# A change to a kernel

A Trainium2 kernel in raw Bass. Each change is traced through the code before it is run; then its result is given, and at the end why.

## The inputs

From the reference program:

~~~python
kernel_name = 'mk_decoder_postln_d2_seqx_r4_80c7e3'
~~~

The reference program's inputs, by name, type and shape:

~~~text
x: float32 [8, 256, 256]
ctx_1024: float32 [8, 120, 256]
L0_attn_kernel: float32 [3, 16, 256, 64]
L0_attn_WO: float32 [1, 1024, 256]
L0_xattn_Wq: float32 [256, 256]
L0_xattn_bq: float32 [256]
L0_xattn_Wk: float32 [256, 256]
L0_xattn_bk: float32 [256]
L0_xattn_Wv: float32 [256, 256]
L0_xattn_bv: float32 [256]
L0_xattn_Wo: float32 [256, 256]
L0_xattn_bo: float32 [256]
L0_ffn_w_gate: float32 [1024, 256]
L0_ffn_w_up: float32 [1024, 256]
L0_ffn_w_down: float32 [256, 1024]
L1_attn_ln1_g: float32 [256]
L1_attn_ln1_b: float32 [256]
L1_attn_ln2_g: float32 [256]
L1_attn_ln2_b: float32 [256]
L1_attn_Wq: float32 [256, 256]
L1_attn_bq: float32 [256]
L1_attn_Wk: float32 [256, 256]
L1_attn_bk: float32 [256]
L1_attn_Wv: float32 [256, 256]
L1_attn_bv: float32 [256]
L1_attn_Wi: float32 [256, 1]
L1_attn_bi: float32 [1]
L1_attn_Wf: float32 [256, 1]
L1_attn_bf: float32 [1]
L1_attn_Wo: float32 [256, 256]
L1_attn_bo: float32 [256]
L1_attn_W1: float32 [256, 768]
L1_attn_b1: float32 [768]
L1_attn_W2: float32 [768, 256]
L1_attn_b2: float32 [256]
L1_xattn_Wq: float32 [256, 256]
L1_xattn_bq: float32 [256]
L1_xattn_Wk1: float32 [256, 256]
L1_xattn_bk1: float32 [256]
L1_xattn_Wk2: float32 [256, 256]
L1_xattn_bk2: float32 [256]
L1_xattn_Wv1: float32 [256, 256]
L1_xattn_bv1: float32 [256]
L1_xattn_Wv2: float32 [256, 256]
L1_xattn_bv2: float32 [256]
L1_xattn_Wo: float32 [256, 256]
L1_xattn_bo: float32 [256]
L1_xattn_g0: float32 [256]
L1_xattn_beta0: float32 [256]
L1_xattn_g1: float32 [256]
L1_xattn_beta1: float32 [256]
L1_ffn_cn_w1: float32 [256, 256]
L1_ffn_cn_b1: float32 [256]
L1_ffn_cn_w2: float32 [256, 128]
L1_ffn_cn_b2: float32 [128]
L1_ffn_cn_w3: float32 [128, 64]
L1_ffn_cn_b3: float32 [64]
L1_ffn_cn_w4: float32 [64, 1]
L1_ffn_cn_b4: float32 [1]
L1_ffn_gc_w1: float32 [256, 128]
L1_ffn_gc_b1: float32 [128]
L1_ffn_gc_w2: float32 [128, 64]
L1_ffn_gc_b2: float32 [64]
L1_ffn_gc_w3: float32 [64, 1]
L1_ffn_gc_b3: float32 [1]
L1_ffn_adaptive_range: float32 [1]
~~~

## The kernel

This version passes the check below. Parts that the changes do not touch are left out, as marked.

~~~python
from contextlib import ExitStack
import concourse.bass as bass
from concourse import mybir
ALU = mybir.AluOpType
ACT = mybir.ActivationFunctionType
AX = mybir.AxisListType
F32 = mybir.dt.float32
BF16 = mybir.dt.bfloat16
P = 128
EPS = 1e-5
MAGIC = 12582912.0
COL_NAMES = ["L0_xattn_bq", "L0_xattn_bk", "L1_attn_ln1_g", "L1_attn_ln1_b", "L1_attn_ln2_g",
# ... lines 13 to 19 left out
    def __init__(self, sem, per, before=0, stride=1):
        self.sem, self.per, self.before, self.stride = sem, per, before, stride
    def rises(self, k):
        return self.before + self.stride * (k - 1) + 1
def first_pass(it):
    return isinstance(it, int) and it == 0
def wait(engine, signal, it, k):
    if signal.rises(k) > 0:
        engine.wait_ge(signal.sem, it * signal.per + signal.rises(k))
# ... lines 29 to 31 left out
def decoder(nc, I, out):
    x, ctx_in = I["x"], I["ctx_1024"]
    B, S, D = x.shape
# ... lines 35 to 37 left out
    KD = D // P
    NB = 2
    NI = B // NB
    T = NB * S // P
    TS = S // P
    N = NB * S
    J = H * DH0 // P
# ... lines 45 to 49 left out
    G3 = I["L1_ffn_cn_w3"].shape[1]
    CYCLES = 3
    NC = NB * M
    W0 = 1.0 / (DH0 * DH0 * H)
    with ExitStack() as es:
        def sb(name, shape, dt=F32):
            return es.enter_context(nc.sbuf_tensor(name, shape, dt))
        def signal(name, per=1):
            return Signal(es.enter_context(nc.semaphore(name)), per)
# ... lines 59 to 65 left out
        def bank(n):
            return PS[:, n, :]
# ... lines 68 to 79 left out
        def view(room, first, parts, shape, dt=F32):
            n = 1
            for d in shape:
                n *= d
            words = n if dt == F32 else n // 2
            flat = room[0:parts, first:first + words]
            flat = flat if dt == F32 else flat.bitcast(dt)
            names = ["abcde"[i] for i in range(len(shape))]
            return flat.rearrange("p (%s) -> p %s" % (" ".join(names), " ".join(names)),
                                  **dict(zip(names[1:], shape[1:])))
        wq0 = sb("wq0", [P, KD, H * DH0])
        wk0 = sb("wk0", [P, KD, H * DH0])
        wv0 = sb("wv0", [P, KD, H * DH0])
        wo0 = sb("wo0", [P, J, D])
# ... lines 94 to 103 left out
        n_w1 = view(late, 7168, P, [KD, D])
        n_w2 = view(late, 7680, P, [KD, G2])
        g_w1 = view(late, 7936, P, [KD, G2])
# ... lines 107 to 112 left out
        col, first = {}, 0
# ... lines 114 to 130 left out
        w_sum = sb("w_sum", [P, 3])
# ... lines 132 to 144 stand in the diff
        k0 = sb("k0", [P, 2, NB, 2, S])
# ... lines 146 to 150 left out
        o0t = view(work, 8192, P, [J, N])
# ... lines 152 to 210 left out
        e1 = view(work, 0, M, [2, HP, 2, S])
# ... lines 212 to 219 stand in the diff
        cpl = sb("cpl", [P, T])
        ncpl = sb("ncpl", [P, T])
# ... lines 222 to 233 stand in the diff
                                               "cols", "rows")}
# ... lines 235 to 238 left out
        small_ready = signal("small_ready")
# ... lines 240 to 245 left out
        w_rounded = signal("w_rounded")
        prep16_turned = signal("prep16_turned")
        prep16_kept = signal("prep16_kept")
        signs_done = signal("signs_done")
        TURNS = ("xa", "x1", "h", "m", "x4", "z0", "c0", "c1", "c2")
        turned, kept = signals("turned", TURNS, NB), signals("turn_kept", TURNS, NB)
        NORMS = ("1", "2", "3", "h", "m", "4", "z0", "z1", "5", "out")
        summed = signals("summed", [n for n in NORMS if n not in ("h", "m", "z0")], NB)
        stats, aggr, var_ready = (signals(n, NORMS, NB) for n in ("stats", "aggr", "var_ready"))
        rstd_ready, shift_ready = signals("rstd_ready", NORMS, NB), signals("shift_ready", NORMS, NB)
# ... lines 256 to 259 left out
        q0_done, k0_done = signal("q0_done", J), signal("k0_done", J)
        q0_kept, k0_kept = signal("q0_kept", J), signal("k0_kept", J)
        U0 = J * NB
# ... lines 263 to 266 left out
        av0_done, o0_kept = signal("av0_done", U0), signal("o0_kept", J)
        y0_done = signal("y0_done", TS)
# ... lines 269 to 303 left out
        GX = NB * KD
        q1_done, q1_kept = signal("q1_done", NB), signal("q1_kept", NB)
        s1_done, m1_done, p1_done = (signal(n, GX * HC) for n in ("s1_done", "m1_done", "p1_done"))
        i1_done, v1p_done, av1_done = (signal(n, 2 * GX) for n in ("i1_done", "v1p_done", "av1_done"))
# ... lines 308 to 311 left out
        x4b_done, z1g_done = signal("x4b_done"), signal("z1g_done", TS)
# ... lines 313 to 348 left out
                sp.dma_start(wo0[e * DH0:(e + 1) * DH0, :, :], wo[e]).then_inc(got["o0"].sem, 16)
# ... lines 350 to 378 left out
        def _(pe):
# ... lines 380 to 399 left out
            def project_rows(it, lhs, weight, kc, width, t, n):
                for k in range(kc):
                    mm = pe.matmul(bank(n)[:, (t % 2) * width:(t % 2 + 1) * width], lhs[:, k, t * P:(t + 1) * P],
                                   weight[:, k, :], start=(k == 0), stop=(k == kc - 1))
                return mm
# ... lines 405 to 434 left out
            def values0(it):
                if first_pass(it):
                    pe.wait_ge(got["v0"].sem, 16 * KD)
                for n in range(2 * T):
                    t, h = n // 2, n % 2
                    if n % (2 * TS) == 0:
                        wait(pe, kept["xa"], it, t // TS + 1)
# ... lines 442 to 459 stand in the diff
                wait(pe, k0_kept, it, j + 1)
# ... lines 461 to 476 left out
            def weigh0(it, u):
# ... lines 478 to 480 left out
                if b == 0:
                    wait(pe, o0_kept, it, j)
                for tt in range(TS):
                    for hh in range(2):
                        mm = pe.matmul(bank(6)[hh * DH0:(hh + 1) * DH0, b * S:(b + 1) * S],
# ... lines 486 to 499 stand in the diff
                    pe.wait_ge(prep_kept.sem, 4)
# ... lines 501 to 505 left out
            def context_feature_major(n, weight, src, done):
# ... lines 507 to 510 left out
                mm.then_inc(done.sem, 1)
            def context_token_major(n, weight, src, done):
# ... lines 513 to 516 left out
                mm.then_inc(done.sem, 1)
# ... lines 518 to 586 left out
            def down(it, t):
# ... lines 588 to 628 left out
            def mlp1(it, u):
                b, c0 = u // (C1 // 2), 2 * (u % (C1 // 2))
# ... lines 631 to 657 left out
            def weigh_1(it, m):
# ... lines 659 to 666 left out
                mm.then_inc(av1_done.sem, 1)
# ... lines 668 to 674 left out
            def out_1(it, b):
# ... lines 676 to 682 stand in the diff
                    else:
                        wait(pe, st_done, it, NB * (r - 1) + b + 1)
                    turn(it, "c%d" % r, xs["5"] if r == 0 else state[:, (r - 1) % 2], b)
                for b in range(NB):
                    wait(pe, kept["c%d" % r], it, b + 1)
# ... lines 688 to 693 stand in the diff
                        mm = pe.matmul(bank(4 + b)[:, 0:S], n_w2[:, k, :], h1[:, k, b * S:(b + 1) * S],
                                       start=(k == 0), stop=(k == KD - 1))
                    mm.then_inc(hh2_done.sem, 1)
                if r == 0:
                    global_net_2(it)
                for b in range(NB):
                    wait(pe, hh2_kept, it, NB * r + b + 1)
                    pe.matmul(bank(4 + b)[0:G3, S:2 * S], n_w3[:, :], h2[:, b * S:(b + 1) * S], start=True, stop=True
                              ).then_inc(hh3_done.sem, 1)
                if r == 0:
                    global_net_3(it)
                for b in range(NB):
                    wait(pe, hh3_kept, it, NB * r + b + 1)
                    for ts in range(TS):
                        t = TS * b + ts
                        mm = pe.matmul(bank(4 + b)[:, ts:ts + 1], h3[:, t * P:(t + 1) * P], n_w4[:, :], start=True, stop=True)
                    mm.then_inc(tf_done.sem, 1)
# ... lines 711 to 715 left out
            def global_net_2(it):
                wait(pe, gg1_kept, it, 1)
                pe.matmul(bank(6)[0:G3, NB:2 * NB], g_w2[:, :], gh1[:, :], start=True, stop=True).then_inc(gg2_done.sem, 1)
# ... lines 719 to 723 left out
            def start0(it):
                wait(pe, x_in, it, 16)
                for b in range(NB):
# ... lines 727 to 740 stand in the diff
                        if first_pass(it):
# ... lines 742 to 749 left out
                    if u == 8:
# ... lines 751 to 757 stand in the diff
                for n in range(UX + 1):
# ... lines 759 to 779 left out
            def layer1(it):
# ... lines 781 to 801 left out
                wait(pe, o1_kept, it, GX - 1)
                turn_normed(it, "z0", xs["z0"], 0)
                weigh_1(it, 2 * GX - 1)
                out_1(it, 0)
# ... lines 806 to 813 stand in the diff
                queries_1(it, b)
            def context_rest(it):
                for kv in range(2):
                    context1(it, kv)
                for kv in range(2):
                    context1_values(it, kv)
# ... lines 820 to 825 stand in the diff
            pe.wait_ge(got["x1"].sem, 16 * 2)
            pe.wait_ge(got["ffn1"].sem, 16 * 7)
            pe.wait_ge(small_ready.sem, N_SMALL)
            with pe.Fori(1, NI) as it:
# ... lines 830 to 844 stand in the diff
                                            scale=scale[:, c:c + 1], bias=bias[:, c:c + 1])
                op.then_inc(kept[name].sem, 1)
            def keep_queries(it, b, n, dst, bias, done, signal_kept):
                wait(act, done, it, b + 1)
# ... lines 849 to 852 left out
            def apply_norm(it, name, src, dst, b):
                wait(act, shift_ready[name], it, b + 1)
                for t in range(TS * b, TS * b + TS):
                    op = act.activation(dst[:, t, :], src(t), ACT.Identity, scale=rstd[:, t:t + 1], bias=nshift[:, t:t + 1])
                op.then_inc(normed[name].sem, 1)
            def of_res(t):
                return res[:, t, :]
            def keep_cross_weights():
                for i, n in enumerate(xw_names):
                    act.wait_ge(prep_turned.sem, i + 1)
                    act.copy(x0w[n][:, :, :].rearrange("p k d -> p (k d)"), bank(7)).then_inc(prep_kept.sem, 1)
            def keep_ffn_weights():
                for i, (n, w) in enumerate((("gate", wg16), ("up", wu16), ("down", wd16))):
                    for g in range(2):
                        u = 2 * i + g
                        act.wait_ge(prep16_turned.sem, u + 1)
                        dst = w[:, g, :] if n != "down" else w[:, 4 * g:4 * g + 4, :].rearrange("p k d -> p (k d)")
                        act.copy(dst, bank16(7)).then_inc(prep16_kept.sem, 1)
            def keep_q0(it, j):
                wait(act, q0_done, it, j + 1)
                act.mul(q0[:, j % 2, :], bank(0), W0).then_inc(q0_kept.sem, 1)
# ... lines 874 to 881 left out
            def keep_e0t(it, u):
                wait(act, t0_done, it, 2 * u + 2)
                act.copy(e0t[:, u % 2, 1, :, :].rearrange("p a b -> p (a b)"), bank(5)).then_inc(t0_kept_a.sem, 1)
            def keep_o0(it, j):
                wait(act, av0_done, it, NB * (j + 1))
                act.copy(o0t[:, j, :], bank(6)).then_inc(o0_kept.sem, 1)
# ... lines 888 to 902 stand in the diff
                    if u >= 2 and u % 2 == 1:
                        keep_o0(it, (u - 2) // 2)
                    if u % 2 == 0 and u // 2 + 1 < J:
# ... lines 906 to 911 stand in the diff
                        wait(act, ctx_turned, it, 1)
                        act.copy(ctxt[:, :, :].rearrange("p k n -> p (k n)"), bank(7)[:, 0:KD * NC]).then_inc(ctx_kept.sem, 1)
                    if u == 14 and first_pass(it):
# ... lines 915 to 922 stand in the diff
                        m = (n - 1) // 2
# ... lines 924 to 936 left out
                def keep_hidden(t):
                    wait(act, hq_turned, it, t + 1)
                    act.copy(hqt[:, t % 2, :, :].rearrange("p c s -> p (c s)"), bank16(4 + t % 2)).then_inc(hq_kept.sem, 1)
                keep_quantized(0)
                for t in range(T):
# ... lines 942 to 951 left out
                    wait(act, hq_turned, it, t - 1)
# ... lines 953 to 958 stand in the diff
            def context_rest(it):
                for kv in range(2):
                    wait(act, k1_done, it, kv + 1)
                    for c in range(KD):
                        op = act.activation(k1[:, kv, c, :], bank(kv)[:, c * NC:(c + 1) * NC], ACT.Identity,
                                            bias=col["L1_xattn_bk%d" % (kv + 1)][:, c:c + 1])
                    op.then_inc(k1_kept.sem, 1)
            def layer1(it):
# ... lines 967 to 976 left out
                for b in range(NB):
# ... lines 978 to 982 left out
# ... lines 983 to 995 stand in the diff
# ... lines 996 to 1002 left out
# ... lines 1003 to 1012 stand in the diff
                    if r == 0:
                        wait(act, av1_done, it, m - 1)
# ... lines 1015 to 1019 left out
                    if n == GX // 2 * HC + 9:
                        apply_norm(it, "z0", lambda t: bank(2 + t // 2)[:, (t % 2) * D:(t % 2 + 1) * D], xs["z0"], 0)
# ... lines 1022 to 1030 stand in the diff
                    for b in range(NB):
                        wait(act, hh1_done, it, NB * r + b + 1)
                        for c in range(KD):
                            op = act.activation(h1[:, c, b * S:(b + 1) * S], bank(2 + b)[:, c * S:(c + 1) * S], ACT.Gelu,
                                                bias=col["L1_ffn_cn_b1"][:, c:c + 1])
                        op.then_inc(hh1_kept.sem, 1)
                    if r == 0:
# ... lines 1038 to 1043 stand in the diff
                                       bias=col["L1_ffn_cn_b2"][:, 0:1]).then_inc(hh2_kept.sem, 1)
                    if r == 0:
                        wait(act, gg2_done, it, 1)
                        act.activation(gh2[:, :], bank(6)[0:G3, NB:2 * NB], ACT.Gelu, bias=g_b2[:, 0:1]).then_inc(gg2_kept.sem, 1)
# ... lines 1048 to 1059 left out
            act.dma_start(cols[:, :], I["cols"]).then_inc(got["cols"].sem, 16)
            act.dma_start(n_b3[:, :], I["L1_ffn_cn_b3"].rearrange("(p c) -> p c", c=1)).then_inc(got["cols"].sem, 16)
            act.dma_start(g_b2[:, :], I["L1_ffn_gc_b2"].rearrange("(p c) -> p c", c=1)).then_inc(got["cols"].sem, 16)
            act.dma_start(rows[:, :, :], I["rows"].partition_broadcast(P)).then_inc(got["rows"].sem, 16)
# ... lines 1064 to 1078 stand in the diff
        def _(dve):
            def norm_stats(it, name, src, b):
# ... lines 1081 to 1091 left out
                dve.tensor_scalar(nmean[:, h], mv[:, h, 0], -1.0, None, ALU.mult).then_inc(var_ready[name].sem, 1)
            def norm_summed(it, name, b):
                wait(dve, summed[name], it, b + 1)
                norm_stats(it, name, of(res), b)
            def of(tile):
                return lambda t: tile[:, t, :]
            def halfbank(first, hf):
                return bank(first + hf).rearrange("p (t d) -> p t d", t=2)
            def pair(tile, hf):
                return tile[:, 2 * hf:2 * hf + 2, :]
# ... lines 1102 to 1113 left out
            def round_weight(i, n, step):
                flat = wn[n][:, :, :].rearrange("p a b -> p (a b)")
                if step == 0:
                    dve.wait_ge(w_scaled.sem, 2)
                    dve.tensor_scalar(flat, flat, w_scale[:, i:i + 1], MAGIC, ALU.mult, ALU.add).then_inc(w_rounding.sem, 1)
# ... lines 1119 to 1121 left out
                else:
                    dve.wait_ge(w_rounding.sem, 2 * i + 2)
                    dve.tensor_scalar(wn16[n][:, :], flat, -1.0, None, ALU.max).then_inc(w_rounded.sem, 1)
            def keep_k0(it, j):
                wait(dve, k0_done, it, j + 1)
                for hh in range(2):
                    rows = slice(hh * DH0, (hh + 1) * DH0)
                    op = dve.tensor_copy(k0[rows, j % 2, :, hh, :], bank(1)[rows, :].rearrange("p (b s) -> p b s", b=NB))
                op.then_inc(k0_kept.sem, 1)
# ... lines 1131 to 1139 left out
            def keep_e0t(it, u):
# ... lines 1141 to 1161 stand in the diff
                    if first_pass(it):
                        if 2 <= u < 5:
                            sum_weight(u - 2, ("gate", "up", "down")[u - 2])
# ... lines 1165 to 1180 left out
                    if u == 8:
                        wait(dve, vx_done, it, 1)
                        for b in range(NB):
                            op = dve.tensor_tensor(vxp[:, b, :, ::2, :],
                                                   bank(7)[0:M, b * D:(b + 1) * D].rearrange("p (a e d) -> p a e d", e=2, d=DH),
                                                   row["L0_xattn_bv"][0:M, :].rearrange("p (a e d) -> p a e d", e=2, d=DH), ALU.add)
# ... lines 1187 to 1193 stand in the diff
                    wait(dve, xb_done, it, 1)
                    dve.tensor_tensor(pair(res, b), halfbank(4, b), pair(xb, b), ALU.add).then_inc(summed["2"].sem, 1)
                    norm_summed(it, "2", b)
# ... lines 1197 to 1238 left out
                for t in range(T):
# ... lines 1240 to 1256 left out
                    dve.tensor_scalar(hscale[:, one], hinv[:, one], 127.0, None, ALU.mult).then_inc(h_scale.sem, 1)
                    wait(dve, h_scale, it, t + 1)
                    dve.tensor_scalar(hid[:, t % 2, :], hid[:, t % 2, :], hscale[:, one], MAGIC, ALU.mult, ALU.add
                                      ).then_inc(h_tmp.sem, 1)
                wait(dve, h_down, it, T)
                for b in range(NB):
                    wait(dve, y3_done, it, b + 1)
                    for t in range(TS * b, TS * b + TS):
                        op = dve.scalar_tensor_tensor(out=res[:, t, :], in0=bank(6 + b)[:, (t % 2) * D:(t % 2 + 1) * D],
                                                      scalar=down_scale[:, t:t + 1], in1=xs["2"][:, t, :],
                                                      op0=ALU.mult, op1=ALU.add)
                    op.then_inc(summed["3"].sem, 1)
# ... lines 1269 to 1273 left out
            def context_rest(it):
                for kv in range(2):
                    wait(dve, v1_done, it, kv + 1)
                    for b in range(NB):
                        op = dve.tensor_tensor(v1[:, kv, b, :], bank(2 + kv)[0:M, b * D:(b + 1) * D],
                                               row["L1_xattn_bv%d" % (kv + 1)][0:M, :], ALU.add)
                    op.then_inc(v1_kept.sem, 1)
            def layer1(it):
                wait(dve, fi_done, it, NB)
                dve.tensor_tensor(z_fi[:, :, :], bank(6)[:, 0:2 * T].rearrange("p (t e) -> p t e", e=2),
                                  bfi[:, :].unsqueeze(1).to_broadcast([P, T, 2]), ALU.add).then_inc(fi_z.sem, 1)
# ... lines 1285 to 1340 left out
                def scale_values(m):
# ... lines 1342 to 1346 left out
                    wait(dve, av1_done, it, m - 1)
# ... lines 1348 to 1352 left out
                def keep_o1(g):
                    b, c = g // KD, g % KD
                    wait(dve, av1_done, it, 2 * g + 2)
# ... lines 1356 to 1360 left out
                for n in range(GX * HC):
                    m, par, r = n // HP, n // HP % 2, n % HP
                    wait(dve, s1_done, it, n + 1)
                    if r == 0:
# ... lines 1365 to 1371 stand in the diff
                    if n == GX // 2 * HC + 7:
                        stats_z0(0)
# ... lines 1374 to 1380 stand in the diff
                    wait(dve, out0_done, it, b + 1)
# ... lines 1382 to 1394 stand in the diff
                                      ).then_inc(x5_signed.sem, 1)
                for r in range(CYCLES):
                    if r == 0:
                        wait(dve, kept["c0"], it, NB)
# ... lines 1399 to 1405 left out
                        dve.tensor_scalar(base[:, :], gth[:, :], reach7[:, 0:1], 0.1, ALU.mult, ALU.add)
# ... lines 1407 to 1412 stand in the diff
                        h = slice(TS * b, TS * b + TS)
                        wait(dve, tf_tanh, it, NB * r + b + 1)
                        dve.tensor_scalar(cpl[:, h], tf[:, h], reach3[:, 0:1], base[:, b:b + 1], ALU.mult, ALU.add)
# ... lines 1416 to 1424 left out
                for b in range(NB):
# ... lines 1426 to 1429 left out
                    dve.scalar_tensor_tensor(out=pair(res, b)[:, :, 64:128], in0=start[:, :, 64:128], scalar=-1.0,
                                             in1=final[:, :, 64:128], op0=ALU.mult, op1=ALU.subtract
                                             ).then_inc(summed["out"].sem, 1)
# ... lines 1433 to 1437 left out
            dve.wait_ge(got["cols"].sem, 16 * N_COLS)
            dve.wait_ge(got["rows"].sem, 16 * N_ROWS)
            for dst, src, f in ((half_b4, b4, 0.5), (half_gb3, gb3, 0.5), (reach3, reach, 0.3), (reach7, reach, 0.7),
# ... lines 1441 to 1446 stand in the diff
            dve.tensor_scalar(g_w1[64:128, 0, :], g_w1[64:128, 0, :], -1.0, None, ALU.mult).then_inc(small_ready.sem, 1)
            with dve.Fori(1, NI) as it:
# ... lines 1449 to 1457 stand in the diff
        def _(pool):
            def pause(k):
                pool.tensor_tensor(pool_pause[:, k % 2:k % 2 + 1], minus_half[:, 0:1], minus_half[:, 0:1], ALU.add)
            def rstd_of(it, name, b):
                h = slice(TS * b, TS * b + TS)
                wait(pool, var_ready[name], it, b + 1)
                pool.tensor_tensor(rstd[:, h], var[:, h], minus_half[:, h], ALU.pow).then_inc(rstd_ready[name].sem, 1)
                wait(pool, rstd_ready[name], it, b + 1)
                pool.tensor_tensor(nshift[:, h], nmean[:, h], rstd[:, h], ALU.mult).then_inc(shift_ready[name].sem, 1)
# ... lines 1467 to 1473 stand in the diff
                    for st in range(TS):
                        for hh in range(2):
# ... lines 1476 to 1481 stand in the diff
                    pause(m)
                    for h in range(HC):
                        op = pool.tensor_scalar(kxm[:, m % 2, h, :], kx[:, c, b * M:(b + 1) * M],
                                                head_mask[:, h:h + 1], 1.0, ALU.mult, ALU.mult)
                    op.then_inc(kxm_done.sem, 1)
                wait(pool, av0_done, it, U0)
                wait(pool, kx_kept, it, 1)
                mask_x(0)
                mask_x(1)
                rstds_of(it, "1")
                wait(pool, normed["1"], it, NB)
                wait(pool, y0_done, it, TS)
                pool.tensor_tensor(xb[:, :, :], xs["1"][:, :, :], row["L0_xattn_bo"][:, :].unsqueeze(1).to_broadcast([P, T, D]),
                                   ALU.add).then_inc(xb_done.sem, 1)
                mask_x(2)
                mask_x(3)
                for n in ("2", "3", "h"):
                    rstds_of(it, n)
            def layer1(it):
# ... lines 1501 to 1516 left out
                pool.tensor_tensor(xb1[:, :, :], xs["4"][:, :, :], row["L1_xattn_beta1"][:, :].unsqueeze(1).to_broadcast([P, T, D]),
                                   ALU.add).then_inc(x4b_done.sem, 1)
                mask_1(2)
                mask_1(3)
                for b in range(NB):
                    rstd_of(it, "z0", b)
                    wait(pool, normed["z0"], it, b + 1)
                    h = slice(TS * b, TS * b + TS)
                    pool.tensor_tensor(aff[:, h, :], xs["z0"][:, h, :],
                                       row["L1_xattn_g0"][:, :].unsqueeze(1).to_broadcast([P, TS, D]), ALU.mult
                                       ).then_inc(z0g_done.sem, 1)
                    wait(pool, z0g_done, it, b + 1)
# ... lines 1529 to 1535 stand in the diff
            pool.memset(upto[:, :], 1.0).then_inc(filled.sem, 1)
# ... lines 1537 to 1560 left out
            pool.wait_ge(const_ready.sem, N_CONST)
# ... lines 1562 to 1569 stand in the diff
        "L1_attn_ln1_g", "L1_attn_ln1_b", "L1_attn_ln2_g", "L1_attn_ln2_b", "L1_attn_Wv", "L1_attn_bv",
# ... lines 1571 to 1598 left out
~~~

## The check

Each version is built for the chip and then run in the instruction-level simulator with its race detector on. The run must end, and the outputs must be finite and agree with the reference within bounds. A version can fail by a data race, a semaphore race, a deadlock, NaN or inf, wrong values, a read of memory that it has not written, or a refusal by the build. The simulator fills memory that was never written with NaN and refuses most reads of bytes that still belong to an earlier tile.

## Change 1, to the kernel above

~~~diff
--- before.py
+++ after.py
@@ -132,13 +132,15 @@
         xa = sb("xa", [P, T, D])
         ctx = sb("ctx", [M, NB, D])
         x3_room, xh_room, x5_room = sb("x3_room", [P, T * D]), sb("xh_room", [P, T * D]), sb("x5_room", [P, T * D])
-        xs = {n: sb("x_" + n, [P, T, D]) for n in ("1", "2")}
+        x1_room = sb("x1_room", [P, T * D])
+        xs = {"1": view(x1_room, 0, P, [T, D]), "2": sb("x_2", [P, T, D])}
         xs["m"] = xs["z0"] = xs["z1"] = xs["1"]
         xs["4"] = xs["2"]
         xs["3"], xs["h"], xs["5"] = (view(r, 0, P, [T, D]) for r in (x3_room, xh_room, x5_room))
         y = xs["5"]
         res = sb("res", [P, T, D])
         turned_a = sb("turned_a", [P, KD, N])
+        turned_x = view(x3_room, 0, P, [KD, N])
         work = sb("work", [P, 14016])
         v0 = view(work, 0, P, [T, H * DH0])
         q0 = view(work, 12288, P, [2, N])
@@ -212,8 +214,8 @@
         v1p = sb("v1p", [M, 2, HP, 2, 2, DH])
         o1 = view(work, 9984, P, [KD, N])
         aff = gated
-        state = view(work, 0, P, [2, T, D])
-        h1 = view(work, 2048, P, [KD, N])
+        state = view(work, 4096, P, [2, T, D])
+        h1 = view(work, 6144, P, [KD, N])
         h2 = view(work, 9984, P, [N])
         h3 = view(work, 9984 + N, G3, [N])
         tf = sb("tf", [P, T])
@@ -222,12 +224,12 @@
         gsum = sb("gsum", [P, KD, NB])
         gh1 = sb("gh1", [P, NB])
         gh2 = sb("gh2", [G3, NB])
-        gh2w = view(work, 3072, G3, [NB, P])
+        gh2w = view(work, 7168, G3, [NB, P])
         gth = sb("gth", [P, NB])
         base, nbase = sb("base", [P, NB]), sb("nbase", [P, NB])
         x0n = {n: view(late, 6144 + 512 * i, P, [KD, D]) for i, n in enumerate(xw_names)}
         wn = {"gate": view(late, 0, P, [C0, D]), "up": view(late, 2048, P, [C0, D]), "down": view(late, 4096, P, [KD, F0])}
-        wn16 = {n: view(r, 0, P, [2048], BF16) for n, r in zip(("gate", "up", "down"), (x3_room, xh_room, x5_room))}
+        wn16 = {n: view(r, 0, P, [2048], BF16) for n, r in zip(("gate", "up", "down"), (x1_room, xh_room, x5_room))}
         x_in = signal("x_in", 16)
         ctx_in_s = signal("ctx_in", 16)
         got = {n: signal("got_" + n) for n in ("v0", "qk0", "o0", "x0", "ffn0", "ctx", "attn1", "x1", "ffn1",
@@ -442,18 +444,18 @@
                     if n >= 2:
                         wait(pe, (v0_kept_a, v0_kept_v)[n % 2], it, n // 2)
                     for k in range(KD):
-                        mm = pe.matmul(bank(2 + n % 2), turned_a[:, k, t * P:(t + 1) * P],
+                        mm = pe.matmul(bank(2 + n % 2), turned_x[:, k, t * P:(t + 1) * P],
                                        wv0[:, k, h * 512:(h + 1) * 512], start=(k == 0), stop=(k == KD - 1))
                     mm.then_inc(v0_done.sem, 1)
-            def project0(it, j):
+            def project0(it, j, kind):
                 if first_pass(it) and j == 0:
                     pe.wait_ge(got["qk0"].sem, 16 * 2 * KD)
-                for b, w, done, kept in ((0, wq0, q0_done, q0_kept), (1, wk0, k0_done, k0_kept)):
-                    wait(pe, kept, it, j)
-                    for k in range(KD):
-                        mm = pe.matmul(bank(b), w[:, k, j * P:(j + 1) * P], turned_a[:, k, :],
-                                       start=(k == 0), stop=(k == KD - 1))
-                    mm.then_inc(done.sem, 1)
+                w, done, read = ((wq0, q0_done, q0_kept), (wk0, k0_done, k0_kept))[kind]
+                wait(pe, read, it, j)
+                for k in range(KD):
+                    mm = pe.matmul(bank(kind), w[:, k, j * P:(j + 1) * P], turned_x[:, k, :],
+                                   start=(k == 0), stop=(k == KD - 1))
+                mm.then_inc(done.sem, 1)
             def scores0(it, u):
                 j, b = u // NB, u % NB
                 wait(pe, q0_kept, it, j + 1)
@@ -486,14 +488,19 @@
                                        v0[:, TS * b + tt, (2 * j + hh) * DH0:(2 * j + hh + 1) * DH0],
                                        e0t[:, u % 2, hh, tt, :], start=(tt == 0), stop=(tt == TS - 1))
                 mm.then_inc(av0_done.sem, 1)
-            def out0(it):
-                if first_pass(it):
-                    pe.wait_ge(got["o0"].sem, 16 * 2)
-                wait(pe, o0_kept, it, J)
-                for t in range(T):
-                    mm = project_rows(it, o0t, wo0, J, D, t, 2 + t // 2)
-                    if t % 2:
-                        mm.then_inc(y0_done.sem, 1)
+            def out0(it, t, lo, hi):
+                if t == 0 and lo == 0:
+                    if first_pass(it):
+                        pe.wait_ge(got["o0"].sem, 16 * 2)
+                    wait(pe, q0_kept, it, J)
+                    wait(pe, k0_kept, it, J)
+                if t == 0:
+                    wait(pe, o0_kept, it, hi)
+                for j in range(lo, hi):
+                    mm = pe.matmul(bank(t // 2)[:, (t % 2) * D:(t % 2 + 1) * D], o0t[:, j, t * P:(t + 1) * P], wo0[:, j, :],
+                                   start=(j == 0), stop=(j == J - 1))
+                if t % 2 and hi == J:
+                    mm.then_inc(y0_done.sem, 1)
             def turn_context(it):
                 wait(pe, ctx_in_s, it, 16)
                 if first_pass(it):
@@ -676,7 +683,7 @@
                 wait(pe, kept["z0"], it, b + 1)
                 wait(pe, p1_done, it, GX * HC - 3 + b)
                 project_batch(it, turned_a, c_w["Wo"], KD, b, 4 + b).then_inc(y5_done.sem, 1)
-            def coupling_net(it, r):
+            def coupling_net(it, r, then=None):
                 for b in range(NB):
                     if r == 0:
                         wait(pe, x5_signed, it, b + 1)
@@ -688,6 +695,9 @@
                     project_columns(n_w1, b, 2 + b, turned_a).then_inc(hh1_done.sem, 1)
                 if r == 0:
                     global_net_1(it)
+                if then is not None:
+                    for kind in range(2):
+                        project0(then, 0, kind)
                 for b in range(NB):
                     wait(pe, hh1_kept, it, NB * r + b + 1)
                     for k in range(KD):
@@ -727,14 +737,15 @@
                     turn(it, "xa", xa, b)
                 values0(it)
             def layer0(it):
-                project0(it, 0)
                 for u in range(U0 + 2):
                     if u < U0:
                         scores0(it, u)
+                    if u // 2 + 1 < J:
+                        project0(it, u // 2 + 1, u % 2)
                     if u >= 2:
                         weigh0(it, u - 2)
-                    if u % 2 == 0 and u // 2 + 1 < J:
-                        project0(it, u // 2 + 1)
+                    if u in (U0 - 1, U0 + 1):
+                        out0(it, u - (U0 - 1), 0, J - 2)
                     if 1 <= u <= U0:
                         turn0(it, u - 1)
                     if u == 2:
@@ -751,7 +762,8 @@
                         context0_values(it)
                     if u == 14 and first_pass(it):
                         turn_ffn_weights()
-                out0(it)
+                for t in range(T):
+                    out0(it, t, (J - 2, 0)[t % 2], J)
                 for b in range(NB):
                     turn_normed(it, "x1", xs["1"], b)
                     queries_x(it, b)
@@ -806,8 +818,9 @@
                 turn_back(it, 1)
                 turn_normed(it, "z0", xs["z0"], 1)
                 out_1(it, 1)
+            def layer1_ffn(it, then=None):
                 for r in range(CYCLES):
-                    coupling_net(it, r)
+                    coupling_net(it, r, then if r == CYCLES - 1 else None)
             def turn_x4(it, b):
                 wait(pe, normed["4"], it, b + 1)
                 turn(it, "x4", xs["4"], b)
@@ -820,6 +833,8 @@
             pe.wait_ge(const_ready.sem, N_CONST)
             pe.wait_ge(zeroed.sem, N_ZEROED)
             start0(0)
+            for kind in range(2):
+                project0(0, 0, kind)
             layer0(0)
             pe.wait_ge(got["ctx"].sem, 16 * 4)
             pe.wait_ge(got["attn1"].sem, 16 * (4 + 2 * KD))
@@ -830,15 +845,18 @@
                 context_rest(it - 1)
                 layer1(it - 1)
                 start0(it)
+                layer1_ffn(it - 1, then=it)
                 layer0(it)
             context_rest(NI - 1)
             layer1(NI - 1)
+            layer1_ffn(NI - 1)
         @blk.scalar
         def _(act):
             def keep(it, name, b, scale=None, bias=None):
                 wait(act, turned[name], it, b + 1)
                 if scale is None:
-                    op = act.copy(turned_a[:, :, b * S:(b + 1) * S], bank(b).rearrange("p (c s) -> p c s", c=KD))
+                    dst = turned_x if name == "xa" else turned_a
+                    op = act.copy(dst[:, :, b * S:(b + 1) * S], bank(b).rearrange("p (c s) -> p c s", c=KD))
                 else:
                     for c in range(KD):
                         op = act.activation(turned_a[:, c, b * S:(b + 1) * S], bank(b)[:, c * S:(c + 1) * S], ACT.Identity,
@@ -888,15 +906,17 @@
             def start0(it, last=None):
                 for b in range(NB):
                     keep(it, "xa", b)
-                if last is not None:
-                    wait(act, summed["out"], last, NB)
                 for t in range(T):
                     wait(act, v0_done, it, 2 * t + 1)
+                    if last is not None and t == 0:
+                        wait(act, av1_done, last, 2 * GX)
                     act.copy(v0[:, t, 0:512], bank(2)).then_inc(v0_kept_a.sem, 1)
-                    if last is not None and t in (1, 2):
-                        apply_norm(last, "out", of_res, y, t - 1)
-            def layer0(it):
-                keep_q0(it, 0)
+                    if last is not None:
+                        norm_before_ffn(last, t)
+            def norm_before_ffn(it, n):
+                name = ("z1", "5")[n // 2]
+                apply_norm(it, name, of_res, xs[name], n % 2)
+            def layer0(it, last=None):
                 for u in range(U0 + 2):
                     if u < U0:
                         exp0(it, u)
@@ -906,6 +926,8 @@
                         keep_q0(it, u // 2 + 1)
                     if 1 <= u <= U0:
                         keep_e0t(it, u - 1)
+                    if last is not None and u in (4, 5):
+                        apply_norm(last, "out", of_res, y, u - 4)
                     if u == 2 and first_pass(it):
                         keep_cross_weights()
                     if u == 4:
@@ -915,8 +937,8 @@
                         keep_ffn_weights()
                 for b in range(NB):
                     apply_norm(it, "1", of_res, xs["1"], b)
-                for b in range(NB):
                     keep(it, "x1", b)
+                for b in range(NB):
                     keep_queries(it, b, 6 + b, qx, col["L0_xattn_bq"], qx_done, qx_kept)
                 for n in range(UX + 1):
                     if n >= 1:
@@ -953,6 +975,7 @@
                     act.activation(hq[:, t % 2, :], hid[:, t % 2, :], ACT.Identity, bias=minus_magic[:, 0:1]
                                    ).then_inc(h_q.sem, 1)
                 keep_hidden(T - 1)
+                context_rest(it)
                 for n in ("3", "h"):
                     for b in range(NB):
                         apply_norm(it, n, of_res if n == "3" else (lambda t: xs["3"][:, t, :]), xs[n], b)
@@ -983,13 +1006,13 @@
                     op.then_inc(decay_done.sem, 1)
                 for b in range(NB):
                     apply_norm(it, "m", of_res, xs["m"], b)
+                    keep(it, "m", b, col["L1_attn_ln2_g"], col["L1_attn_ln2_b"])
                 def square(u):
                     b, c0 = u // (C1 // 2), 2 * (u % (C1 // 2))
                     wait(act, lm_done, it, u + 1)
                     act.activation(mt[:, c0:c0 + 2, b * S:(b + 1) * S], lm[:, u % 2, :].rearrange("p (c s) -> p c s", c=2),
                                    ACT.Square).then_inc(mt_done.sem, 1)
                 for b in range(NB):
-                    keep(it, "m", b, col["L1_attn_ln2_g"], col["L1_attn_ln2_b"])
                     for u in range(C1 // 2 * b, C1 // 2 * (b + 1)):
                         c0 = 2 * (u % (C1 // 2))
                         wait(act, z1_done, it, u + 1)
@@ -1003,10 +1026,13 @@
                 square(C1 - 1)
                 for b in range(NB):
                     apply_norm(it, "4", of_res, xs["4"], b)
+                    if b == 0:
+                        keep(it, "x4", 0)
                 for n in range(GX * HC):
                     if n in (0, 3):
                         b = n // 3
-                        keep(it, "x4", b)
+                        if b:
+                            keep(it, "x4", b)
                         keep_queries(it, b, 2 + b, q1, col["L1_xattn_bq"], q1_done, q1_kept)
                     m, par, r = n // HP, n // HP % 2, n % HP
                     wait(act, m1_done, it, n + 1)
@@ -1022,9 +1048,7 @@
                 keep(it, "z0", 0, col["L1_xattn_g0"], col["L1_xattn_beta0"])
                 apply_norm(it, "z0", lambda t: bank(2 + t // 2)[:, (t % 2) * D:(t % 2 + 1) * D], xs["z0"], 1)
                 keep(it, "z0", 1, col["L1_xattn_g0"], col["L1_xattn_beta0"])
-                for n in ("z1", "5"):
-                    for b in range(NB):
-                        apply_norm(it, n, of_res, xs[n], b)
+            def layer1_ffn(it, then=None):
                 for r in range(CYCLES):
                     for b in range(NB):
                         keep(it, "c%d" % r, b)
@@ -1038,6 +1062,8 @@
                         wait(act, gg1_done, it, 1)
                         act.activation(gh1[:, :], bank(6)[:, 0:NB], ACT.Gelu, scale=1.0 / S, bias=col["L1_ffn_gc_b1"][:, 0:1]
                                        ).then_inc(gg1_kept.sem, 1)
+                    if then is not None and r == CYCLES - 1:
+                        keep_q0(then, 0)
                     for b in range(NB):
                         wait(act, hh2_done, it, NB * r + b + 1)
                         act.activation(h2[:, b * S:(b + 1) * S], bank(4 + b)[:, 0:S], ACT.Gelu,
@@ -1064,15 +1090,18 @@
             act.dma_start(scalars[:, :], I["scalars"].partition_broadcast(P)).then_inc(got["rows"].sem, 16)
             act.wait_ge(got["cols"].sem, 16 * N_COLS)
             start0(0)
+            keep_q0(0, 0)
             layer0(0)
             act.wait_ge(small_ready.sem, N_SMALL)
             with act.Fori(1, NI) as it:
-                context_rest(it - 1)
                 layer1(it - 1)
                 start0(it, it - 1)
-                layer0(it)
-            context_rest(NI - 1)
+                layer1_ffn(it - 1, then=it)
+                layer0(it, last=it - 1)
             layer1(NI - 1)
+            for n in range(2 * NB):
+                norm_before_ffn(NI - 1, n)
+            layer1_ffn(NI - 1)
             for b in range(NB):
                 apply_norm(NI - 1, "out", of_res, y, b)
         @blk.vector
@@ -1141,21 +1170,22 @@
                 wait(dve, t0_done, it, 2 * u + 1)
                 dve.tensor_copy(e0t[:, u % 2, 0, :, :].rearrange("p a b -> p (a b)"), bank(4)).then_inc(t0_kept_v.sem, 1)
             def start0(it, last=None):
-                if last is not None:
-                    wait(dve, summed["out"], last, NB)
                 for t in range(T):
+                    if last is not None:
+                        sum_before_ffn(last, t)
                     wait(dve, v0_done, it, 2 * t + 2)
+                    if last is not None and t == 0:
+                        wait(dve, av1_done, last, 2 * GX)
                     dve.tensor_copy(v0[:, t, 512:1024], bank(3)).then_inc(v0_kept_v.sem, 1)
-                    if last is not None and t < NB:
-                        norm_summed(last, "out", t)
-            def layer0(it):
-                keep_k0(it, 0)
+            def layer0(it, last=None):
                 for u in range(U0 + 2):
                     if 1 <= u <= U0:
                         inverse0(it, u - 1)
                     if u < U0:
                         max0(it, u)
-                    if u % 2 == 0 and u // 2 + 1 < J:
+                    if last is not None and u in (3, 4):
+                        norm_summed(last, "out", u - 3)
+                    if u % 2 == 1 and u // 2 + 1 < J:
                         keep_k0(it, u // 2 + 1)
                     if 1 <= u <= U0:
                         keep_e0t(it, u - 1)
@@ -1187,7 +1217,7 @@
                         op.then_inc(vx_kept.sem, 1)
                 for b in range(NB):
                     wait(dve, y0_done, it, b + 1)
-                    dve.tensor_tensor(pair(res, b), halfbank(2, b), pair(xa, b), ALU.add).then_inc(summed["1"].sem, 1)
+                    dve.tensor_tensor(pair(res, b), halfbank(0, b), pair(xa, b), ALU.add).then_inc(summed["1"].sem, 1)
                     norm_summed(it, "1", b)
                 def sum_2(b):
                     wait(dve, yx_done, it, b + 1)
@@ -1365,7 +1395,7 @@
                         wait(dve, p1_done, it, HP * (m - 1))
                     dve.tensor_reduce(nmax1[:, par, r, :], bank(4 + n % 4)[0:M, :].rearrange("p (v s) -> p v s", v=2), AX.X,
                                       ALU.max, negate=True).then_inc(m1_done.sem, 1)
-                    if r == 2 and m:
+                    if r == 1 and m:
                         scale_values(m - 1)
                     if r == 0 and par == 1 and m > 1:
                         keep_o1(m // 2 - 1)
@@ -1374,7 +1404,9 @@
                 scale_values(2 * GX - 1)
                 keep_o1(GX - 1)
                 stats_z0(1)
-                for b in range(NB):
+            def sum_before_ffn(it, n):
+                b = n % NB
+                if n < NB:
                     wait(dve, y5_done, it, b + 1)
                     dve.tensor_tensor(pair(res, b), halfbank(4, b), broad(row["L1_xattn_bo"]), ALU.add).then_inc(y5_biased.sem, 1)
                     wait(dve, y5_biased, it, b + 1)
@@ -1382,13 +1414,14 @@
                     dve.scalar_tensor_tensor(out=pair(res, b), in0=pair(res, b), scalar=0.0, in1=pair(aff, b),
                                              op0=ALU.max, op1=ALU.add).then_inc(summed["z1"].sem, 1)
                     norm_summed(it, "z1", b)
-                wait(dve, x4b_done, it, 1)
-                for b in range(NB):
+                else:
+                    wait(dve, x4b_done, it, 1)
                     wait(dve, normed["z1"], it, b + 1)
                     dve.tensor_tensor(pair(aff, b), pair(xs["z1"], b), broad(row["L1_xattn_g1"]), ALU.mult).then_inc(z1g_done.sem, 1)
                     wait(dve, z1g_done, it, b + 1)
                     dve.tensor_tensor(pair(res, b), pair(aff, b), pair(xb1, b), ALU.add).then_inc(summed["5"].sem, 1)
                     norm_summed(it, "5", b)
+            def layer1_ffn(it, then=None):
                 for b in range(NB):
                     wait(dve, normed["5"], it, b + 1)
                     dve.tensor_scalar(pair(xs["5"], b)[:, :, 64:128], pair(xs["5"], b)[:, :, 64:128], -1.0, None, ALU.mult
@@ -1407,6 +1440,8 @@
                         dve.tensor_scalar(nbase[:, :], gth[:, :], nreach7[:, 0:1], -0.1, ALU.mult, ALU.add
                                           ).then_inc(base_done.sem, 1)
                         wait(dve, base_done, it, 1)
+                    if then is not None and r == CYCLES - 1:
+                        keep_k0(then, 0)
                     old = xs["5"] if r == 0 else state[:, (r - 1) % 2]
                     new = state[:, r % 2]
                     for b in range(NB):
@@ -1441,6 +1476,7 @@
                                 (nreach3, reach, -0.3), (nreach7, reach, -0.7)):
                 dve.tensor_scalar(dst[:, :], src[:, :], f, None, ALU.mult).then_inc(small_ready.sem, 1)
             start0(0)
+            keep_k0(0, 0)
             layer0(0)
             dve.wait_ge(got["ffn1"].sem, 16 * 7)
             dve.tensor_scalar(n_w1[64:128, 0, :], n_w1[64:128, 0, :], -1.0, None, ALU.mult).then_inc(small_ready.sem, 1)
@@ -1449,9 +1485,13 @@
                 context_rest(it - 1)
                 layer1(it - 1)
                 start0(it, it - 1)
-                layer0(it)
+                layer1_ffn(it - 1, then=it)
+                layer0(it, last=it - 1)
             context_rest(NI - 1)
             layer1(NI - 1)
+            for n in range(2 * NB):
+                sum_before_ffn(NI - 1, n)
+            layer1_ffn(NI - 1)
             for b in range(NB):
                 norm_summed(NI - 1, "out", b)
         @blk.gpsimd
@@ -1467,7 +1507,7 @@
             def rstds_of(it, name):
                 for b in range(NB):
                     rstd_of(it, name, b)
-            def layer0(it):
+            def layer0(it, last=None):
                 for u in range(U0):
                     wait(pool, i0_done, it, u + 1)
                     pause(u)
@@ -1476,6 +1516,8 @@
                             op = pool.tensor_scalar(e0[:, u % 2, st, hh, :], e0[:, u % 2, st, hh, :],
                                                     inv0[:, u % 2, st, hh:hh + 1], 1.0, ALU.mult, ALU.mult)
                     op.then_inc(n0_done.sem, 1)
+                    if last is not None and u in (3, 4):
+                        rstd_of(last, "out", u - 3)
                 def mask_x(m):
                     b, c = m // KD, m % KD
                     wait(pool, sx_done, it, TS * (m - 1))
@@ -1529,7 +1571,7 @@
                     pool.tensor_tensor(aff[:, h, :], aff[:, h, :],
                                        row["L1_xattn_beta0"][:, :].unsqueeze(1).to_broadcast([P, TS, D]), ALU.add
                                        ).then_inc(out0_done.sem, 1)
-                for n in ("z1", "5", "out"):
+                for n in ("z1", "5"):
                     rstds_of(it, n)
             pool.memset(ident[:, :], 0.0).then_inc(filled.sem, 1)
             pool.memset(ident16[:, :], 0.0).then_inc(filled.sem, 1)
@@ -1562,8 +1604,9 @@
             layer0(0)
             with pool.Fori(1, NI) as it:
                 layer1(it - 1)
-                layer0(it)
+                layer0(it, last=it - 1)
             layer1(NI - 1)
+            rstds_of(NI - 1, "out")
 _INS = ["x", "ctx_1024", "L0_attn_kernel", "L0_attn_WO",
         "L0_xattn_Wq", "L0_xattn_bq", "L0_xattn_Wk", "L0_xattn_bk", "L0_xattn_Wv", "L0_xattn_bv", "L0_xattn_Wo", "L0_xattn_bo",
         "L0_ffn_w_gate", "L0_ffn_w_up", "L0_ffn_w_down",
~~~

### Trace

1. Hunks in diff order.
 - Rooms: `xs["1"]` becomes a view of new `x1_room`; new `turned_x` on `x3_room`; `wn16["gate"]` moves from `x3_room` to `x1_room`.
 - `state`, `h1`, `gh2w` move within `work` to words 4096, 6144, 7168.
 - PE `values0`/`project0` read `turned_x`; `project0` is split by `kind` (bank 0 for q0, bank 1 for k0).
 - PE `out0` is split by token tile and head range, and moves from banks 2/3 to 0/1.
 - PE `coupling_net` gets `then`; the coupling cycles leave `layer1` for `layer1_ffn`, after `start0(it)`.
 - ACT: `keep` writes `turned_x` for "xa"; "z1" and "5" norms go into `start0`; "out" norms go into `layer0` at u 4 and 5; the `x1`, `m`, `x4` keeps come earlier; `context_rest(it)` moves inside `layer0`, before norms "3" and "h".
 - - DVE: `sum_before_ffn` in `start0`; "out" statistics at u 3 and 4; `keep_k0` on odd u; res of "1" read from `halfbank(0, b)`; `scale_values` at r 1.
 - Pool: "out" rstds move into `layer0` at u 3 and 4, with a tail call.

2. Room check. `xs["1"]` and `turned_x` are each [T, D] or [KD, N] fp32 in rooms of T*D words. With N = 512, T = 4, KD = 2 and D = 256 (the bank views of 512 words fit these), KD*N = 1024 = T*D. The growth is nil, because the former `x_1` tile had the same size. `turned_x` shares `x3_room` with `xs["3"]`. `xs["3"]` is written by ACT's norm "3" late in `layer0`, after the last `project0` read (u = 13), with the q0/k0 keeps and the whole of `out0` in between. The sharing is ordered within one item.

3. `work` rooms. `state` takes 4096..6143, `h1` 6144..7167 and `gh2w` from 7168, all below `o0t` at 8192. `v0`, [T, H*DH0] = 4 x 1024 words, covers 0..4095. So `v0` for the next item no longer meets `state`. The new wait `wait(act, av1_done, last, 2 * GX)`, and its twin on DVE, guards the first `v0` write against layer 1's attention tiles such as `e1` at 0. That closes the overlap for those readers.

4. Split `out0`. With U0 = 16 and J = 8, u = 15 runs t = 0, j = 0..5 into bank 0, columns 0..D-1; u = 17 runs t = 2, j = 0..5 into bank 1. The tail then runs t = 0, j = 6..7; t = 1, j = 0..7; t = 2, j = 6..7; t = 3. Could the `start` of t = 1 clear the bits of an open group in bank 0? The Trainium skill's PSUM page says a first matmul clears the written-bits of the whole bank in its quadrants. Group t = 0 is already complete when t = 1 starts, and its data stays. The same holds for bank 1. No partial sum is lost.

5. Banks 0 and 1 against their previous readers: `out0(it, 0, 0, 6)` waits for `q0_kept` J and `k0_kept` J. Both are the last reads of banks 0 and 1 there. The first wait for `o0_kept` asks for hi = 6. At u = 15 ACT has done `keep_o0` for u = 3, 5, ..., 13, which are j = 0..5, and none of those depends on PE work beyond `weigh0` 11. That wait can be met.

6. `project0` split. At u = 0 PE issues q for j = 1, at u = 1 k for j = 1; ACT keeps q on even u and DVE keeps k on odd u. The last trip is u = 13, kind 1, j = 7, and `scores0(14)` needs exactly these. The order is consistent on the three engines. For j = 0, all three engines issue the project/keep after `start0(0)`, or within the last coupling cycle, before `layer0`.

7. ACT `context_rest(it)` in `layer0`. In the first item ACT runs, inside `layer0(0)`: `keep_hidden(T - 1)`, `context_rest(0)`, then `for n in ("3", "h"): ... apply_norm`. Its first line is `wait(act, k1_done, it, kv + 1)`. Who raises `k1_done`? PE's `context_rest`, through `context1(it, kv)`. In PE that call still stands inside the Fori, as `context_rest(it - 1)`. Ahead of it, after `layer0(0)`, stand the got waits and `pe.wait_ge(small_ready.sem, N_SMALL)`.

8. Who completes `small_ready`? DVE raises it 6 times in the loop before `start0(0)` (half_b4, half_gb3, reach3, reach7, nreach3, nreach7). The remaining two come after `layer0(0)`: the `n_w1` and `g_w1` negations, each with `.then_inc(small_ready.sem, 1)`. The value of `N_SMALL` is left out. PE is a reader of `n_w1` and `g_w1`, and this wait is on the semaphore that their negations raise, so the count is likely 8.

9. Can DVE leave `layer0(0)` while ACT waits at `k1_done`? DVE's `layer0` forms `summed["3"]` from `y3_done`, then lines 1269 to 1273 are not shown. Printed neighbours narrow what they hold. ACT's `apply_norm(it, "h", ...)` takes `xs["3"]` as source and waits for `shift_ready["h"]`; Pool's `layer0` runs `rstds_of` for "2", "3", "h", waiting for `var_ready["h"]`, which only DVE's `norm_stats` raises. DVE's `context_rest` has no such statistic and `layer1` opens with `fi_done`. So the statistics of "h" belong at the end of DVE's `layer0`. They read `xs["3"]`, which ACT writes in `apply_norm(it, "3")`, so DVE must have `normed["3"]` first.

10. The ring: ACT at `k1_done` = 0 has not issued norm "3". DVE waits for `normed["3"]` inside `layer0(0)`, so `small_ready` stays at 6. PE waits for 8 before its first `context_rest`, so `k1_done` stays 0. Before the change ACT issued norms "3" and "h" first and met `k1_done` afterwards, inside the Fori, so the ring was open. Engine queues are in order, so no schedule goes round it.

11. Could the ring be met only in later items? For it >= 1 PE has no `small_ready` wait between `layer0` and `context_rest`, and k1 comes before the values, so that case runs on. The first item decides.

12. Remaining places. ACT's `keep("x1", 0)` before norm "1" of b = 1: PE turns b = 0 and its queries before b = 1, and the keep depends only on norm 0. The `x4` move, and the `m` move for b = 0, have the same form. Pool's "out" rstds at u 3 and 4 follow DVE's statistics at u 3 and 4, and ACT applies at 4 and 5; Pool's u = 3 step waits only for `var_ready["out"]`, which DVE raises in its own trip 3.

13. Weighing. Data placement and PSUM groups appear sound where printed. The certain fault is the cycle ACT `k1_done` -> PE `small_ready` -> DVE `normed["3"]` -> ACT, in the first item on every schedule. The one inferred link is DVE's unshown wait for `normed["3"]`. The forecast is a hang before the Fori's first context projection.

Verdict before the run: it deadlocks (chance of passing: 7 in 100).

### Result

The version deadlocked.

~~~text
DeadlockException: Deadlock detected!
simulate(): machine quiescent with 33 timeline(s) still parked — deadlock:
  core 0 I-1069: parked on SemWait { wait: SyncWait { sync_type: semaphore, id: 117, ant_name: Some("small_ready"), wait_mode: sem_ge_imm, wait_value: Some(8), wait_reg: None }, receive_overhead_ns: 12 }
  core 0 I-3613: parked on SemWait { wait: SyncWait { sync_type: semaphore, id: 162, ant_name: Some("k1_done"), wait_mode: sem_ge_imm, wait_value: Some(1), wait_reg: None }, receive_overhead_ns: 8 }
  core 0 I-5318: parked on SemWait { wait: SyncWait { sync_type: semaphore, id: 136, ant_name: Some("normed"), wait_mode: sem_ge_imm, wait_value: Some(5), wait_reg: None }, receive_overhead_ns: 7 }
[cut]
~~~

## Trying a fix

Steps 7 to 10 found this ring. In the message PE is parked on `small_ready` at 8, ACT on `k1_done` at 1 and, likely, DVE on the cut-short name `normed` at 5; the rest is cut. A repair must let the k1 projection run before the negations. Only `n_w1` and `g_w1` need PE's wait, so it belongs before `coupling_net`.

~~~diff
--- before.py
+++ after.py
@@ -820,4 +820,5 @@
                 out_1(it, 1)
             def layer1_ffn(it, then=None):
+                pe.wait_ge(small_ready.sem, N_SMALL)
                 for r in range(CYCLES):
                     coupling_net(it, r, then if r == CYCLES - 1 else None)
@@ -841,5 +842,4 @@
             pe.wait_ge(got["x1"].sem, 16 * 2)
             pe.wait_ge(got["ffn1"].sem, 16 * 7)
-            pe.wait_ge(small_ready.sem, N_SMALL)
             with pe.Fori(1, NI) as it:
                 context_rest(it - 1)
~~~

PE now reaches `context_rest(0)` and raises `k1_done`; ACT goes on to norm "3", DVE leaves `layer0(0)` and makes the last two increments, and PE still waits for 8 before reading the negated weights. The risk lies in places the hang hid: the early `keep("m", 1)` if PE turns that batch later, and `aff` or other unshown rooms beside the next item's `v0`. These leave the outcome likely but open. Chance of passing: 66 in 100.

The patched version deadlocked.

~~~text
DeadlockException: Deadlock detected!
simulate(): machine quiescent with 24 timeline(s) still parked — deadlock:
  Core 0: ACT waits for PE, PE waits for ACT.
  The program has branches, so an instruction said to be still to come may never run.
  Core 0: ACT is stuck at I-3980 (TensorCopy, kernel.py:859): turned (Sem128) is 14 and must be >= 19. PE I-1106 (Matmult, kernel.py:386) adds 1 on each pass of its loop, and PE is stuck in that loop at I-1648; 31 more instructions would add to it.
  Core 0: PE is stuck at I-1648 (Matmult, kernel.py:447): turn_kept (Sem129) is 12 and must be >= 19. ACT I-3645 (Activation, kernel.py:862) adds 1 on each pass of its loop, an
~~~

### A second try, on top of the first

The ring of the first try is gone: item 0 passes `context_rest` and `layer1`, and a fault it hid shows. ACT needs `turned` at 19 and has 14; PE needs `turn_kept` at 19 and has 12; the rest is cut. All nine `TURNS` likely share one semaphore per side, 18 counts an item, so "xa" of item 1 begins at 19. Item 0 gives six names, 12 counts; the two turns of "xa" make 14. The six counts of "c0" to "c2" now come only in `layer1_ffn(it - 1, then=it)`, after `start0(it)`: that placing set it off. "xa" needs counts of its own, since the last item has no next "xa" and a mere renumbering would fall short there. `NORMS` keeps its order, "out" before the next "1".

~~~diff
--- before.py
+++ after.py
@@ -251,5 +251,6 @@
         signs_done = signal("signs_done")
         TURNS = ("xa", "x1", "h", "m", "x4", "z0", "c0", "c1", "c2")
-        turned, kept = signals("turned", TURNS, NB), signals("turn_kept", TURNS, NB)
+        turned, kept = signals("turned", TURNS[1:], NB), signals("turn_kept", TURNS[1:], NB)
+        turned["xa"], kept["xa"] = signal("turned_xa", NB), signal("turn_xa_kept", NB)
         NORMS = ("1", "2", "3", "h", "m", "4", "z0", "z1", "5", "out")
         summed = signals("summed", [n for n in NORMS if n not in ("h", "m", "z0")], NB)
~~~

Both sides count "xa" at 2 an item, and the other eight names keep their mutual order at 16, so item 1's turns and keeps meet whether the coupling cycles run before or after. New risks are two more semaphores against the kernel's limit and `signals` returning something other than a dictionary. A race in unshown rooms, such as `aff` beside the new `v0`, could still be hidden behind both hangs. Chance of passing: 72 in 100.

The patched version passed the check.

The run confirms both cures together on the simulator; the patched version was not run on a chip. The second run alone showed the ring gone. Nothing is given up: `context_rest(it)` stays ahead of the norms, and the `small_ready` wait in `layer1_ffn` is already met in later items. The second try guessed at `signals`; the passing run bears that out. One wording in the first try is false, "the cut-short name `normed`": the message prints `Some("normed")` whole. Its "A repair must let the k1 projection run before the negations" is too strict: moving ACT's `context_rest` back behind the norms would open the ring too. The second try's ""xa" needs counts of its own" is also too strict: separate counts for "c0" to "c2" would restore the order of the other six names as well.

## Why change 1 failed

The code sets the first rule: each engine takes its stream in order, and a count can only come from an instruction that has issued. Before the change ACT ran `context_rest(it - 1)` inside the Fori, after the norms "3" and "h", which kept the ring open. A chip would hang too: the Trainium skill's page on hangs lists an unsatisfiable set of semaphore waits as a cause.

The second rule concerns a semaphore that several names share: a wait for one name asks for the counts of all names ahead of it, in this item and in earlier ones, so the names must be raised in the numbered order. Before the change the coupling cycles stood at the end of `layer1`, ahead of `start0(it)`, so "c2" of one item came before "xa" of the next. The change swaps the two phases. PE then reaches the first product of `values0` with the cycles of the item before still ahead of it, and ACT waits for turns that PE has not issued.

The trace in hindsight. The forecast of a hang was right, and steps 7 to 10 decided it. Steps 8 and 9 inferred `N_SMALL` = 8 and DVE's wait from left-out lines; the first message settles the two values. Step 13, "The one inferred link is DVE's unshown wait", is false: `N_SMALL` = 8 was a second inferred link.

Step 11, "so that case runs on", is false: with the first ring cured, item 1 still deadlocked, in `start0(1)`. No step recounted the shared turn signals after "xa" moved ahead of "c0".

Step 12, "waits only for `var_ready["out"]`", is false: Pool's trip 3 also waits for `i0_done`, and `rstd_of` for `rstd_ready`. The patched version passes with that order, so the slip did no harm.

To carry over. When a block of one engine moves earlier, follow the producer of each of its waits back through the earlier waits on the producer's own engine, in the first item and in a later one, one-time setup waits included. When phases swap order, recount signals that share one semaphore in a fixed order.
